# A change to a kernel

A Trainium2 kernel in raw Bass. Each change is traced through the code before it is run; then its result is given, and at the end why.

## The inputs

The reference program's inputs, by name, type and shape:

~~~text
x: float32 [8, 256, 128]
ctx_1024: float32 [8, 256, 128]
mask_BxSxS2_bf1: bool [8, 256, 256]
L0_attn_mem: float32 [64, 128]
L0_attn_wq: float32 [128, 128]
L0_attn_wk: float32 [128, 128]
L0_attn_wv: float32 [128, 128]
L0_attn_wo: float32 [128, 128]
L0_attn_w1: float32 [512, 128]
L0_attn_b1: float32 [512]
L0_attn_w2: float32 [128, 512]
L0_attn_b2: float32 [128]
L0_attn_lin1: float32 [128, 128]
L0_attn_lin2: float32 [128, 128]
L0_attn_alpha: float32 []
L0_attn_theta: float32 []
L0_xattn_wq: float32 [128, 128]
L0_xattn_bq: float32 [128]
L0_xattn_wk: float32 [128, 128]
L0_xattn_bk: float32 [128]
L0_xattn_wv: float32 [128, 128]
L0_xattn_bv: float32 [128]
L0_xattn_wo: float32 [128, 128]
L0_xattn_bo: float32 [128]
L0_ffn_router_w: float32 [8, 128]
L0_ffn_w1: float32 [8, 128, 512]
L0_ffn_w2: float32 [8, 512, 128]
L1_attn_W_Q: float32 [128, 128]
L1_attn_W_K: float32 [128, 128]
L1_attn_W_V: float32 [128, 128]
L1_xattn_igate_w: float32 [8, 384]
L1_xattn_igate_b: float32 [8]
L1_xattn_fgate_w: float32 [8, 384]
L1_xattn_fgate_b: float32 [8]
L1_xattn_out_w: float32 [128]
L1_ffn_gate_w: float32 [8, 128]
L1_ffn_gate_b: float32 [8]
L1_ffn_expert_w: float32 [8, 128, 128]
L1_ffn_expert_b: float32 [8, 128]
~~~

## The kernel

This version passes the check below. Parts that the changes do not touch are left out, as marked.

~~~python
from contextlib import ExitStack
import concourse.bass as bass
from concourse import mybir
F32 = mybir.dt.float32
BF16 = mybir.dt.bfloat16
U8 = mybir.dt.uint8
U32 = mybir.dt.uint32
ALU = mybir.AluOpType
ACT = mybir.ActivationFunctionType
AX = mybir.AxisListType
P = 128
B, S, D = 8, 256, 128
NB = 2
STEPS = B // NB
T = NB * S
NC = T // P
QC = S // P
M = 64
KW = M + S
HID = 512
FC = HID // P
H0, DH0 = 4, 32
WIN = 64
KB = P + WIN
H1, DH1 = 16, 8
E = 8
CAP = int(1.25 * B * S * 2 / E) + 1
H2, DH2 = 8, 16
EPS = 1e-5
NEG = -float(2 ** 100)
TERMS = [(0, 0), (0, 1), (0, 2), (1, 0), (1, 1), (2, 0)]
class Signal:
    def __init__(self, sem, per=1, primed=0):
        self.sem, self.per, self.primed = sem, per, primed
    def at(self, step, n=None):
        return self.sem, step * self.per + (self.per if n is None else n) + self.primed
    def before(self, step):
        return self.sem, step * self.per + self.primed
    def prime(self, eng):
        eng.sem_inc(self.sem, self.primed)
def wait_apart(eng, passed, sem, value):
    eng.wait_ge(sem, value)
    eng.sem_inc(passed.sem, 1)
class Chain:
    def __init__(self, eng, links, step):
        self.eng, self.links, self.step, self.n = eng, links, step, 0
    def link(self, ins, apart=None):
        self.n += 1
        ins.then_inc(self.links.sem, 1)
        if apart:
            wait_apart(self.eng, apart, *self.links.at(self.step, self.n))
        else:
            self.eng.wait_ge(*self.links.at(self.step, self.n))
    def close(self):
        assert self.n == self.links.per, (self.links.sem, self.n)
def decoder_kernel(nc, a, out, parts_dram):
    with ExitStack() as ctx:
        def sb(name, shape, dt=F32, scope=ctx):
            return scope.enter_context(nc.sbuf_tensor(name, shape, dt))
        def signal(name, per=1, primed=0):
            return Signal(ctx.enter_context(nc.semaphore(name)), per, primed)
        bank = [ctx.enter_context(nc.psum_tensor(f"bank{i}", [P, 512], F32)) for i in range(8)]
        square = ["L0_attn_wqT", "L0_attn_wkT", "L0_attn_wvT", "L0_attn_woT", "L0_attn_lin1T", "L0_attn_lin2T",
                  "L0_xattn_wqT", "L0_xattn_wkT", "L0_xattn_wvT", "L0_xattn_woT",
                  "L1_attn_W_Q", "L1_attn_W_K", "L1_attn_W_V"]
# ... lines 66 to 103 left out
        eps = sb("eps", [P, 1])
        vT_all = sb("vT_all", [P, STEPS * T])
        hT = sb("hT", [P, FC, T + M])
        load_w = signal("load_w", 16)
        passed = signal("passed")
        const_ready = signal("const_ready")
        zeros_made = signal("zeros_made", 6)
# ... lines 111 to 113 left out
        xin_loaded = signal("xin_loaded", 16)
        xtok_loaded = signal("xtok_loaded", 16)
        mem_qk = signal("mem_qk")
        mem_q_done = signal("mem_q_done")
# ... lines 118 to 124 left out
        NU = NB * QC + 1
# ... lines 126 to 142 left out
        zd_ready = signal("zd_ready", NC + 1, primed=1)
# ... lines 144 to 147 left out
        grads_ready = signal("grads_ready", NC + 1, primed=1)
        grads_added = signal("grads_added", 1, primed=1)
        dve_a = signal("dve_a", 2 * NU + 1 + 3 * (NC + 1))
        act_a = signal("act_a", NC + 1)
        upd_pe = signal("upd_pe")
        upd_dve = signal("upd_dve")
        updated = signal("updated")
        q_stack = sb("q_stack", [P, H1 // 2, T], BF16)
        k_stack = sb("k_stack", [P, H1 // 2, 2, T], BF16)
        v_aug = sb("v_aug", [P, NC, H1, 32])
        neg_max = sb("neg_max", [96, S], BF16)
        seen = sb("seen", [P, E])
# ... lines 160 to 166 left out
        x_in_used = signal("x_in_used", primed=1)
        ctx_used = signal("ctx_used", primed=1)
# ... lines 169 to 176 left out
        merged_tr = signal("merged_tr")
        LN = 6
        var_ready = signal("var_ready", LN)
        rstd_ready = signal("rstd_ready", LN)
        x_norm = signal("x_norm", LN * NC)
# ... lines 182 to 190 left out
        q_parts_ready = signal("q_parts_ready", 3)
        k_saved = signal("k_saved", 16)
        q_saved = [signal(f"q_saved{j}", 16) for j in range(3)]
        q_stacked = signal("q_stacked", 16 * 12)
        k_stacked = signal("k_stacked", 16 * 12)
        v_aug_ready = signal("v_aug_ready")
        XU = NB * H1
# ... lines 198 to 203 left out
        G = 4
# ... lines 205 to 241 left out
        MU = NB * H2
        DEEP = 3
# ... lines 244 to 252 left out
        fl_ready = signal("fl_ready")
        fmax_ready = signal("fmax_ready")
        fe_ready = signal("fe_ready")
        FU = NC * 2
        f_ready = signal("f_ready", FU)
        f_act = signal("f_act", FU, primed=1)
        f_added = signal("f_added", FU, primed=1)
        out_saved = signal("out_saved", 16, primed=16)
        fb_ready = signal("fb_ready")
        dve_b = signal("dve_b", 90)
        pool_b = signal("pool_b", 2)
        scope_a = ExitStack()
        xin = sb("xin", [P, NB, KW], scope=scope_a)
        xtok = sb("xtok", [P, NC + 1, P], scope=scope_a)
        qT_mem = sb("qT_mem", [P, M], scope=scope_a)
# ... lines 268 to 295 left out
        X = sb("X", [P, NC, P], scope=scope_b)
        XT = sb("XT", [P, T], scope=scope_b)
        Y = sb("Y", [P, NC, P], scope=scope_b)
        R = sb("R", [P, NC, P], scope=scope_b)
        bn = sb("bn", [P, NC, 6], scope=scope_b)
        mv = sb("mv", [P, NC, 2], scope=scope_b)
        deviation = sb("deviation", [P, NC], scope=scope_b)
        rstd = sb("rstd", [P, NC], scope=scope_b)
# ... lines 304 to 329 left out
        fgate = sb("fgate", [P, NB, E], scope=scope_b)
# ... lines 331 to 365 left out
        cT = sb("cT", [P, 2, 4, S + P], scope=stage)
        o5 = add_q[:].rearrange("p (b g) s -> p b g s", b=NB)
        den = sb("den", [P, NC, H2], scope=stage)
        hh = o_tok[:].rearrange("p c (h d) -> p c h d", d=DH2)
        hm = sb("hm", [P, 2, NC * H2], scope=stage)
        hrs = sb("hrs", [P, NC * H2], scope=stage)
        gl_act = cT[:].rearrange("p g j s -> p (g j s)")[:, 0:1024].rearrange("p (n f) -> p n f", n=2)
        stage.close()
        stage = ExitStack()
        fb_row = sb("fb_row", [1, 1, E * P], scope=stage)
# ... lines 376 to 380 left out
        def s_banks(u):
            return (bank[5], bank[6]) if u % 2 == 0 else (bank[0], bank[2])
        v_banks = (bank[4], bank[7])
        mlp_banks = (bank[5], bank[6], bank[3], bank[4])
        def zd_banks(c):
            return ((bank[5], bank[6]), (bank[4], bank[2]), (bank[7], bank[1]))[c % 3]
        def q_bank(b, h):
            return bank[4 + h % 4] if b == 0 else bank[4 + h % 2]
        def m_banks(n):
            return ((bank[4], bank[6]), (bank[5], bank[7]), (bank[0], bank[1]))[n % DEEP]
        def k_bank(b, h):
            return bank[6 + h % 2] if b == 0 else bank[4 + h % 4]
        loads_w = [(w[n][:], a[n]) for n in square] + [
            (w1T[:], a["L0_attn_w1T"]), (w2[:], a["L0_attn_w2"]),
            (w2T[:], a["L0_attn_w2T"].rearrange("(k p) d -> p k d", p=P)),
            (b1[:], a["L0_attn_b1_cols"]),
            (b2[:], a["L0_attn_b2"].unsqueeze(1)),
            (b1_rows[:], a["L0_attn_b1"].partition_broadcast(P)),
            (rate[:, 0:1], a["L0_attn_alpha"].partition_broadcast(P)),
            (rate[:, 1:2], a["L0_attn_theta"].partition_broadcast(P)),
            (xtok[0:M, NC, :], a["L0_attn_mem"]),
            (xin[:, 0, 0:M], a["L0_attn_memT"]),
            (xin[:, 1, 0:M], a["L0_attn_memT"]),
        ]
        late_w = [
            (router[:], a["L0_ffn_router_wT"]),
# ... lines 407 to 420 left out
                late_w.append((gates_b[r, :], a[f"L1_xattn_{gate_name}_b"].unsqueeze(1)))
                late_w.append((gates_w[:, b, :, r], a[f"L1_xattn_{gate_name}_wT"].rearrange("(j p) e -> p j e", p=P)))
        late_loaded = signal("late_loaded")
        def of_heads(n, part, s):
            return parts_dram[n, part].rearrange("(p s d) t -> s d p t", s=2, d=DH1)[s]
        @block.sync
        def _(sp):
            out_saved.prime(sp)
            for dst, src in loads_w:
                sp.dma_start(dst, src).then_inc(load_w.sem, 16)
            with sp.Fori(0, STEPS) as i:
                sp.wait_ge(*zd_ready.before(i))
                sp.dma_start(xin[:, :, M:KW], a["xT"][:, bass.ds(i * T, T)].rearrange("d (b t) -> d b t", b=NB)).then_inc(xin_loaded.sem, 16)
                sp.wait_ge(*grads_ready.before(i))
                sp.dma_start(xtok[:, 0:NC, :], a["x"].rearrange("b s d -> (b s) d")[bass.ds(i * T, T), :].rearrange("(c p) d -> p c d", p=P)).then_inc(xtok_loaded.sem, 16)
            sp.wait_ge(*updated.at(0))
            def load(i):
                rows = bass.ds(i * T, T)
                sp.wait_ge(*x_in_used.before(i))
                sp.dma_start(xT_in[:], a["xT"][:, rows]).then_inc(b_x_loaded.sem, 16)
                sp.dma_start(x_in[:], a["x"].rearrange("b s d -> (b s) d")[rows, :].rearrange("(c p) d -> p c d", p=P)).then_inc(b_x_loaded.sem, 16)
                sp.wait_ge(*ctx_used.before(i))
                sp.dma_start(ctxT[:], a["ctxT"][:, rows]).then_inc(b_ctx_loaded.sem, 16)
                sp.dma_start(ctx_tok[:], a["ctx_1024"].rearrange("b s d -> (b s) d")[rows, :].rearrange("(c p) d -> p c d", p=P)).then_inc(b_ctx_loaded.sem, 16)
                sp.dma_start(mask_q[:], a["mask_BxSxS2_bf1"].rearrange("b q k -> (b q) k")[rows, :].rearrange("(c p) k -> p c k", p=P)).then_inc(b_ctx_loaded.sem, 16)
                sp.dma_start(mask_k[:], a["maskT"].rearrange("b k q -> (b k) q")[rows, :].rearrange("(c p) q -> p c q", p=P)).then_inc(b_ctx_loaded.sem, 16)
                for h in range(H2):
                    r = slice(DH2 * h, DH2 * h + DH2)
                    sp.dma_start(kpad2[r, h, :], a["ctxT"][r, rows]).then_inc(b_ctx_loaded.sem, 16)
            def stack(i):
                sp.wait_ge(*k_parts_ready.at(i))
                sp.dma_start(parts_dram[0].rearrange("j d t -> d j t"), k_parts[:]).then_inc(k_saved.sem, 16)
                sp.wait_ge(*k_saved.at(i))
                for s in range(2):
                    for r, (_, part) in enumerate(TERMS):
                        sp.dma_start(k_stack[64 * s + DH1 * r:64 * s + DH1 * (r + 1), :, s, :], of_heads(0, part, s)).then_inc(k_stacked.sem, 16)
                for j in range(3):
                    sp.wait_ge(*q_parts_ready.at(i, j + 1))
                    sp.dma_start(parts_dram[1, j], q_parts[:, j, :]).then_inc(q_saved[j].sem, 16)
                for j in range(3):
                    sp.wait_ge(*q_saved[j].at(i))
                    for r in [r for r, term in enumerate(TERMS) if term[0] == j]:
                        for s in range(2):
                            sp.dma_start(q_stack[64 * s + DH1 * r:64 * s + DH1 * (r + 1)], of_heads(1, j, s)).then_inc(q_stacked.sem, 16)
            def save(i):
                sp.wait_ge(*x_norm.at(i))
                sp.dma_start(out.rearrange("b s d -> (b s) d")[bass.ds(i * T, T), :].rearrange("(c p) d -> p c d", p=P), Y[:]).then_inc(out_saved.sem, 16)
            load(0)
            with sp.Fori(0, STEPS - 1) as i:
                stack(i)
                load(i + 1)
                save(i)
            stack(STEPS - 1)
            save(STEPS - 1)
            sp.wait_ge(*out_saved.before(STEPS))
        @block.gpsimd
        def _(pool):
            bias_summed.prime(pool)
            def select(made, tile, op, fill, base, pattern, channel):
                made.link(pool.affine_select(out=tile, in_=tile, compare_op=op, fill=fill, base=base,
                                             pattern=pattern, channel_multiplier=channel))
# ... lines 482 to 528 left out
            with pool.Fori(0, STEPS) as i:
# ... lines 530 to 532 left out
                pool_chain.link(pool.tensor_copy(k_parts[:, 1, :], kr))
                pool.tensor_tensor(k_parts[:, 2, :], kr, k_parts[:, 1, :], ALU.subtract).then_inc(k_parts_ready.sem, 1)
                wait_apart(pool, passed, *b_ctx_loaded.at(i))
                pool.tensor_scalar(add_q[:], mask_q[:], -1.0, -NEG, ALU.add, ALU.mult)
                pool.tensor_scalar(add_k[:], mask_k[:], -1.0, -NEG, ALU.add, ALU.mult).then_inc(masks_ready.sem, 1)
                pool.wait_ge(*x_norm.at(i, NC))
                pool.tensor_tensor(R[:], X[:], x_bo_rows[:].unsqueeze(1).to_broadcast([P, NC, P]), ALU.add).then_inc(x_plus.sem, 1)
                pool.wait_ge(*x_norm.at(i, 2 * NC))
                pool.tensor_tensor(R[:], X[:], X[:], ALU.add).then_inc(x_twice.sem, 1)
                pool.tensor_scalar(v2_aug[:, :, :, 0:DH2], ctx_tok[:].rearrange("p c (h d) -> p c h d", h=H2), float(DH2) ** -0.5, None, ALU.mult).then_inc(v2_ready.sem, 1)
                pool_chain.close()
        @block.tensor
        def _(pe):
            for primed in (grads_ready, zd_ready):
                primed.prime(pe)
            pe.wait_ge(load_w.sem, 16 * len(loads_w))
            pe.wait_ge(*const_ready.at(0))
            pe.matmul(bank[1][:, 0:M], w["L0_attn_wqT"][:], xin[:, 0, 0:M], start=True, stop=True)
            pe.matmul(bank[1][:, M:2 * M], w["L0_attn_wkT"][:], xin[:, 0, 0:M], start=True, stop=True).then_inc(mem_qk.sem, 1)
            pe.wait_ge(*mem_q_done.at(0))
            pe.wait_ge(*mem_k_done.at(0))
            with pe.Fori(0, STEPS) as i:
                pe.wait_ge(*xin_loaded.at(i))
                pe.matmul(bank[5][:], w["L0_attn_wqT"][:], xin[:, :, M:KW], start=True, stop=True)
                pe.matmul(bank[6][:], w["L0_attn_wkT"][:], xin[:, :, M:KW], start=True, stop=True).then_inc(qk_ready.sem, 1)
                for b in range(NB):
                    for j, (k0, n) in enumerate([(0, P), (P, P), (2 * P, M)]):
# ... lines 560 to 565 left out
                def scores(u):
                    b, c = units[u]
                    if u >= 2:
                        pe.wait_ge(*max_a.at(i, u - 1))
                    for h in range(H0):
                        dst = s_banks(u)[h // 2]
                        col = (h % 2) * KB
                        if c is None:
                            last = pe.matmul(dst[0:M, col:col + M], qT_mem[:], kpad[:, h, 0, 0:M], start=True, stop=True)
                        else:
                            last = pe.matmul(dst[:, col:col + KB], qT[:, b * S + c * P:b * S + (c + 1) * P],
                                             kpad[:, h, b, c * P:c * P + KB], start=True, stop=True)
                    last.then_inc(scores_a.sem, 1)
                def transposes(u):
                    b, c = units[u]
                    if u == 0:
                        pe.wait_ge(*v_copied.at(i))
                    else:
                        pe.wait_ge(*pTa_copied.at(i, u))
                        pe.wait_ge(*pTb_copied.at(i, u))
                    wait_apart(pe, passed, *norm_a.at(i, u + 1))
                    s = u % 2
                    for h in range(H0):
                        if c is None:
                            last = pe.transpose(bank[3][0:M, h * P:h * P + M], probs[0:M, s, h, 0:M], ident[0:M, 0:M])
                        else:
                            pe.transpose(bank[3][:, h * P:(h + 1) * P], probs[:, s, h, 0:P], ident[:])
                            last = pe.transpose(bank[4][0:WIN, h * P:(h + 1) * P], probs[:, s, h, P:KB], ident[:])
                    last.then_inc(pT_a.sem, 1)
                def outputs(u):
                    b, c = units[u]
                    s = u % 2
                    pe.wait_ge(*pTb_copied.at(i, u + 1))
                    wait_apart(pe, passed, *pTa_copied.at(i, u + 1))
                    for h in range(H0):
                        r = slice(DH0 * h, DH0 * h + DH0)
                        if c is None:
                            last = pe.matmul(bank[1][r, 0:M], vtok[0:M, 0, 0, r], probsT_a[0:M, s, h * P:h * P + M], start=True, stop=True)
                        else:
                            dst = bank[7][r, (b * QC + c) * P:(b * QC + c + 1) * P]
                            pe.matmul(dst, vtok[:, b, c, r], probsT_a[:, s, h * P:(h + 1) * P], start=True, stop=False)
                            last = pe.matmul(dst, vtok[0:WIN, b, c + 1, r], probsT_b[:, s, h * P:(h + 1) * P], start=False, stop=True)
                    last.then_inc(pv_a.sem, 1)
# ... lines 609 to 614 left out
                        scores(u + 2)
                    transposes(u)
                    outputs(u)
                pe.wait_ge(*max_a.at(i))
                for k in range(FC):
                    pe.matmul(mlp_banks[k][:], w1T[:, k * P:(k + 1) * P], xin[:, :, M:KW], start=True, stop=True).then_inc(zT_a.sem, 1)
                pe.wait_ge(*oT_copied.at(i))
                pe.matmul(bank[0][:], w["L0_attn_woT"][:], oT[:, 0:T], start=True, stop=True).then_inc(swa_ready.sem, 1)
# ... lines 623 to 638 left out
                def z_and_dh(c):
                    n = P if c < NC else M
                    zb, db = zd_banks(c)
                    if c >= 3:
                        pe.wait_ge(*dz_ready.at(i, c - 2))
                    x_c = xin[:, c // QC, M + (c % QC) * P:M + (c % QC + 1) * P] if c < NC else xin[:, 0, 0:M]
                    pe.matmul(zb[0:n], x_c, w1T[:], start=True, stop=True)
                    pe.matmul(db[0:n], eT[:, c * P:c * P + n], w2[:], start=True, stop=True).then_inc(zd_ready.sem, 1)
# ... lines 647 to 662 left out
                last = pe.transpose(bank[4][:, k * P:(k + 1) * P], grad2[:, k * P:(k + 1) * P], ident[:])
            last.then_inc(upd_pe.sem, 1)
            pe.wait_ge(*updated.at(0))
            pe.wait_ge(*fb_ready.at(0))
            pe.wait_ge(late_loaded.sem, 16 * len(late_w))
            with pe.Fori(0, STEPS) as i:
                def x_transpose(n):
                    for c in range(NC):
                        pe.wait_ge(*x_norm.at(i, (n - 1) * NC + c + 1))
                        last = pe.transpose(bank[7][:, c * P:(c + 1) * P], X[:, c, :], ident[:])
                    last.then_inc(x_tr.sem, 1)
                    pe.wait_ge(*xt_ready.at(i, n))
# ... lines 675 to 700 left out
                def scores_q(b, h):
                    n = b * H1 + h
                    if b == 0 and h >= 4:
                        pe.wait_ge(*s_read.at(i, n - 3))
                    if b > 0 and h >= 2:
                        pe.wait_ge(*s_read.at(i, n - 1))
                    for c in range(QC):
                        last = pe.matmul(q_bank(b, h)[:, c * S:(c + 1) * S],
                                         q_stack[:, h // 2, b * S + c * P:b * S + (c + 1) * P],
                                         k_stack[:, h // 2, h % 2, b * S:(b + 1) * S], start=True, stop=True)
                    last.then_inc(s_ready.sem, 1)
                def maxima_T(b):
                    pe.wait_ge(*s_read.at(i, (b + 1) * H1))
                    for c in range(QC):
                        last = pe.transpose(bank[3][0:H1, c * P:(c + 1) * P], mx[:, c, :], ident[:])
                    last.then_inc(mx_tr.sem, 1)
# ... lines 717 to 729 left out
                def values(b, g):
                    pe.wait_ge(*exp_ready.at(i, b * H1 + 4 * g + 4))
                    for c in range(QC):
                        for j in range(4):
                            last = pe.matmul(bank[g // 2][32 * j:32 * j + 32, (g % 2) * S:(g % 2 + 1) * S],
                                             v_aug[:, b * QC + c, 4 * g + j, :], pT[:, g % 2, j, c, :],
                                             start=(c == 0), stop=(c == QC - 1))
                    last.then_inc(pv_ready.sem, 1)
                def outputs_T(b):
                    pe.wait_ge(*o_copied.at(i, 2 * b + 2))
                    if b > 0:
                        pe.wait_ge(*o_tok_ready.at(i, b))
                    for g in range(G):
                        for c in range(QC):
                            last = pe.transpose(bank[2 + c][:, g * P:(g + 1) * P], o_heads[:, g, c * P:(c + 1) * P], ident[:])
                    last.then_inc(o_tr.sem, 1)
# ... lines 746 to 779 left out
                def up(n):
                    e, k = n // FC, n % FC
                    if n >= 4:
                        pe.wait_ge(*he_ready.at(i, n - 3))
                    pe.matmul(bank[4 + n % 4][:], moe_w1[:, e, k * P:(k + 1) * P], XT[:], start=True, stop=True).then_inc(up_ready.sem, 1)
                def down(e):
                    pe.wait_ge(*he_ready.at(i, (e + 1) * FC))
                    if e >= 2:
                        pe.wait_ge(*down_added.at(i, e - 1))
                    for c in range(NC):
                        for k in range(FC):
                            last = pe.matmul(bank[2 + e % 2][:, c * P:(c + 1) * P], he[:, e % 2, k, c * P:(c + 1) * P],
                                             moe_w2[:, e, k, :], start=(k == 0), stop=(k == FC - 1))
                    last.then_inc(down_ready.sem, 1)
# ... lines 794 to 836 left out
                def gate_products(j):
                    for b in range(NB):
                        last = pe.matmul(bank[0][0:32 + NB * H2, 0:S], gates_w[:, b, j, :], (XT if j == 0 else ctxT)[:, b * S:(b + 1) * S],
                                         start=(j == 1 and b == 0), stop=(j == 0 and b == NB - 1))
                    return last
# ... lines 842 to 847 left out
                GR = NB * H2
# ... lines 849 to 868 left out
                def mixed(n):
                    b, g = n // 2, n % 2
                    pe.wait_ge(*c_ready.at(i, 4 * n + 4))
                    for c, lo, q0, width in ((0, 0, 0, S), (1, S, P, P)):
                        for j in range(4):
                            last = pe.matmul(bank[2 + b][32 * j:32 * j + 32, g * S + q0:g * S + q0 + width],
                                             v2_aug[:, b * QC + c, 4 * g + j, :], cT[:, g, j, lo:lo + width],
                                             start=(c == 0), stop=(c == 1))
                    last.then_inc(pv2_ready.sem, 1)
# ... lines 878 to 888 left out
                            last = pe.transpose(bank[b][:, (c * 2 + g) * P:(c * 2 + g + 1) * P], o5[:, b, g, c * P:(c + 1) * P], ident[:])
                last.then_inc(o5_tr.sem, 1)
                x_transpose(5)
                pe.wait_ge(*rep_ready.at(i))
                for b in range(NB):
                    last = pe.matmul(bank[0][:, b * E:(b + 1) * E], pooled_rep[:, b, :], ffn_gw[:], start=True, stop=True)
                last.then_inc(fl_ready.sem, 1)
                for n in range(FU):
                    c, half = n // 2, n % 2
                    if n >= 4:
                        pe.wait_ge(*f_act.at(i, n - 3))
                    pe.matmul(bank[4 + n % 4][:], XT[:, c * P:(c + 1) * P], ffn_w[:, half * 512:(half + 1) * 512], start=True, stop=False)
                    pe.matmul(bank[4 + n % 4][:], row_sel[:], fb_parts[:, half * 512:(half + 1) * 512], start=False, stop=True).then_inc(f_ready.sem, 1)
        @block.scalar
        def _(act):
            f_act.prime(act)
            act.wait_ge(*sums_zero.at(0))
            for dst, src in late_w:
                act.dma_start(dst, src).then_inc(late_loaded.sem, 16)
            act.wait_ge(*mem_qk.at(0))
            act.copy(qT_mem[:], bank[1][:, 0:M]).then_inc(mem_q_done.sem, 1)
            with act.Fori(0, STEPS) as i:
                act.wait_ge(*qk_ready.at(i))
                act.copy(qT[:], bank[5][:]).then_inc(q_copied.sem, 1)
                for h in range(2, H0):
                    r = slice(DH0 * h, DH0 * h + DH0)
# ... lines 915 to 919 left out
                def exponentials(u):
                    n, keys, s = (M, M, u % 2) if units[u][1] is None else (P, KB, u % 2)
                    act.wait_ge(*max_a.at(i, u + 1))
                    for h in range(H0):
                        last = act.activation(probs[0:n, s, h, 0:keys], probs[0:n, s, h, 0:keys], ACT.Exp,
                                              bias=stats[0:n, s, 4 + h:5 + h], scale=float(DH0) ** -0.5,
                                              accum_out=stats[0:n, s, 8 + h:9 + h])
                    last.then_inc(exp_a.sem, 1)
# ... lines 928 to 954 left out
                for c in range(NC + 1):
# ... lines 956 to 959 left out
                    chain.link(act.activation(sg[0:n, s], zt[0:n, s], ACT.Tanh, scale=0.5))
                    act.activation(sg[0:n, s], sg[0:n, s], ACT.Copy, scale=0.5, bias=0.5).then_inc(sg_ready.sem, 1)
                chain.close()
            with act.Fori(0, STEPS) as i:
                def root(n):
                    act.wait_ge(*var_ready.at(i, n))
                    act.activation(deviation[:], mv[:, :, 1], ACT.Sqrt, bias=eps[:, 0:1]).then_inc(rstd_ready.sem, 1)
                def x_copy(n):
                    root(n)
                    act.wait_ge(*x_tr.at(i, n))
                    act.copy(XT[:], bank[7][:]).then_inc(xt_ready.sem, 1)
# ... lines 971 to 978 left out
                act.activation(g1[:], bank[3][:], ACT.Tanh, scale=0.5).then_inc(g_ready.sem, 1)
                act.wait_ge(*lin_ready.at(i))
                act.activation(g2[:], bank[4][:], ACT.Tanh, scale=0.5).then_inc(g_ready.sem, 1)
                act.wait_ge(*k_parts_ready.at(i))
                x_copy(1)
                for b in range(NB):
                    for h in range(H1):
# ... lines 986 to 1047 left out
                act.activation(fe[:], fl[:], ACT.Exp).then_inc(fe_ready.sem, 1)
                for n in range(FU):
                    act.wait_ge(*f_ready.at(i, n + 1))
                    if n >= 2:
                        act.wait_ge(*f_added.at(i, n - 1))
                    act.activation(gl_act[:, n % 2], bank[4 + n % 4][:], ACT.Gelu).then_inc(f_act.sem, 1)
                root(6)
        @block.vector
        def _(dve):
            for primed in (grads_added, f_added, x_in_used, ctx_used):
                primed.prime(dve)
            for t in (gates_w, dz_sum, e_sum, grad1, grad2):
                last = dve.memset(t[:], 0.0)
# ... lines 1061 to 1088 left out
                def normalise(u):
                    n, keys, s = (M, M, u % 2) if units[u][1] is None else (P, KB, u % 2)
                    dve.wait_ge(*exp_a.at(i, u + 1))
                    chain.link(dve.reciprocal(stats[0:n, s, 12:16], stats[0:n, s, 8:12]))
                    dve.tensor_tensor(probs[0:n, s, :, 0:keys], probs[0:n, s, :, 0:keys],
                                      stats[0:n, s, 12:16].unsqueeze(2).to_broadcast([n, H0, keys]), ALU.mult).then_inc(norm_a.sem, 1)
# ... lines 1095 to 1115 left out
                def biased(c):
                    n, s = (P if c < NC else M), c % 2
                    dve.wait_ge(*zd_ready.at(i, c + 1))
                    dve.tensor_tensor(zt[0:n, s], zd_banks(c)[0][0:n], b1_rows[0:n], ALU.add).then_inc(z_biased.sem, 1)
# ... lines 1120 to 1154 left out
            pro.link(dve.tensor_copy(fb_m[:], fb_row[:, 0]))
            dve.tensor_copy(fb_parts[32:33, :], fb_m[:])
            dve.tensor_tensor(fb_parts[64:65, :], fb_row[:, 0], fb_m[:], ALU.subtract).then_inc(fb_ready.sem, 1)
            with dve.Fori(0, STEPS) as i:
                chain = Chain(dve, dve_b, i)
                def layernorm(n, dst):
                    for c in range(NC):
                        last = dve.bn_stats(bn[:, c, :], R[:, c, :])
                    chain.link(last, passed)
                    for c in range(NC):
                        last = dve.bn_aggr(mv[:, c, :], bn[:, c, :])
                    last.then_inc(var_ready.sem, 1)
                    dve.wait_ge(*rstd_ready.at(i, n))
                    chain.link(dve.reciprocal(rstd[:], deviation[:]))
                    for c in range(NC):
                        dve.tensor_scalar(dst[:, c, :], R[:, c, :], mv[:, c, 0:1], rstd[:, c:c + 1], ALU.subtract, ALU.mult).then_inc(x_norm.sem, 1)
                dve.wait_ge(*v_b.at(i))
                dve.tensor_tensor(v_aug[:, :, :, 0:DH1], bank[0][:].rearrange("p (c h d) -> p c h d", c=NC, h=H1),
                                  x_bv_rows[:].rearrange("p (h d) -> p h d", h=H1).unsqueeze(1).to_broadcast([P, NC, H1, DH1]), ALU.add).then_inc(v_aug_ready.sem, 1)
                dve.wait_ge(*out_mem.at(i))
                dve.tensor_scalar(memT[:], bank[2][:], b2_new[:, 0:1], None, ALU.add).then_inc(memT_ready.sem, 1)
                dve.wait_ge(*g_ready.at(i, 1))
                dve.scalar_tensor_tensor(g1[:], g1[:], 1.0, vT_all[:, bass.ds(i * T, T)], ALU.add, ALU.mult)
                dve.wait_ge(*g_ready.at(i))
                chain.link(dve.scalar_tensor_tensor(g2[:], g2[:], 1.0, memT[:], ALU.add, ALU.mult))
                dve.tensor_tensor(g1[:], g1[:], g2[:], ALU.add).then_inc(merged.sem, 1)
                dve.wait_ge(*merged_tr.at(i))
                r_done = dve.scalar_tensor_tensor(R[:], bank[5][:].rearrange("p (c d) -> p c d", c=NC), 0.5, x_in[:], ALU.mult, ALU.add)
                r_done.then_inc(x_in_used.sem, 1)
                dve.wait_ge(*x_in_used.at(i))
                layernorm(1, X)
                dve.wait_ge(*q_b.at(i))
# ... lines 1187 to 1277 left out
                GR = NB * H2
# ... lines 1279 to 1345 left out
                chain.link(dve.tensor_reduce(fs[:, 0, :], fgate[:], AX.X, ALU.add))
                chain.link(dve.reciprocal(fs[:, 1, :], fs[:, 0, :]))
                chain.link(dve.tensor_tensor(fgate[:], fgate[:], fs[:, 1, :].unsqueeze(2).to_broadcast([P, NB, E]), ALU.mult))
                for n in range(FU):
                    c, half = n // 2, n % 2
                    b = c // QC
                    dve.wait_ge(*f_act.at(i, n + 1))
                    for j in range(4):
                        e = 4 * half + j
                        first = n % 2 == 0 and j == 0
                        ins = dve.scalar_tensor_tensor(R[:, c, :], gl_act[:, n % 2, j * P:(j + 1) * P], fgate[:, b, e:e + 1],
                                                       X[:, c, :] if first else R[:, c, :], ALU.mult, ALU.add)
                        if j < 3:
                            chain.link(ins)
                    ins.then_inc(f_added.sem, 1)
                    dve.wait_ge(*f_added.at(i, n + 1))
                dve.wait_ge(*out_saved.before(i))
                layernorm(6, Y)
                chain.close()
_TRANSPOSED = {"L0_attn_" + n + "T": "L0_attn_" + n for n in ("wq", "wk", "wv", "wo", "lin1", "lin2", "w1", "w2", "mem")}
_TRANSPOSED.update({"L0_xattn_" + n + "T": "L0_xattn_" + n for n in ("wq", "wk", "wv", "wo")})
_TRANSPOSED.update({"L0_ffn_router_wT": "L0_ffn_router_w", "L1_xattn_igate_wT": "L1_xattn_igate_w",
                    "L1_xattn_fgate_wT": "L1_xattn_fgate_w", "L1_ffn_gate_wT": "L1_ffn_gate_w"})
_PLAIN = ["x", "ctx_1024", "mask_BxSxS2_bf1", "L0_attn_mem", "L0_attn_w2", "L0_attn_b1", "L0_attn_b2",
# ... lines 1370 to 1372 left out
def kernel(**inputs):
# ... lines 1374 to 1389 left out
    for name, value in laid.items():
        value = _np.ascontiguousarray(value)
        arrays[f"in_{name}_dram"] = value
        args[name] = nc.dram_tensor(f"in_{name}_dram", value.shape, _mybir.dt.from_np(value.dtype), kind="ExternalInput").ap()
    out = nc.dram_tensor("out_0_dram", (B, S, D), _mybir.dt.float32, kind="ExternalOutput").ap()
    parts_dram = nc.dram_tensor("parts_dram", (2, 3, D, T), _mybir.dt.bfloat16, kind="Internal").ap()
# ... lines 1396 to 1399 left out
~~~

## The check

Each version is built for the chip and then run in the instruction-level simulator with its race detector on. The run must end, and the outputs must be finite and agree with the reference within bounds. A version can fail by a data race, a semaphore race, a deadlock, NaN or inf, wrong values, a read of memory that it has not written, or a refusal by the build. The simulator fills memory that was never written with NaN and refuses most reads of bytes that still belong to an earlier tile. The race detector takes semaphore waits and drains, with what follows from them, as order. Queue order serves between TensorE's matmuls and transposes, except in the row-tile case below; on another engine it does not order a compute instruction's write after an earlier compute instruction's read, whatever the distance. It also counts as data races, when nothing orders them, two engines on one PSUM bank and 32-partition quadrant, reads included; two matmuls from different row tiles of one tiling mode into one bank and quadrant; and two Pool instructions in which different Q7 cores both read or both write the same 16 partitions, the cores being counted from each operand's start partition. A wait on an engine's compute instruction covers its earlier compute instructions. Most reads of SBUF or PSUM bytes last written under another tensor's name are refused, padding included.

## Change 1, to the kernel above

~~~diff
--- before.py
+++ after.py
@@ -51,6 +51,12 @@
             wait_apart(self.eng, apart, *self.links.at(self.step, self.n))
         else:
             self.eng.wait_ge(*self.links.at(self.step, self.n))
+    def mark(self, ins):
+        self.n += 1
+        ins.then_inc(self.links.sem, 1)
+        return self.n
+    def wait(self, n):
+        self.eng.wait_ge(*self.links.at(self.step, n))
     def close(self):
         assert self.n == self.links.per, (self.links.sem, self.n)
 def decoder_kernel(nc, a, out, parts_dram):
@@ -104,7 +110,8 @@
         eps = sb("eps", [P, 1])
         vT_all = sb("vT_all", [P, STEPS * T])
         hT = sb("hT", [P, FC, T + M])
-        load_w = signal("load_w", 16)
+        first_loaded = signal("first_loaded")
+        load_w = signal("load_w")
         passed = signal("passed")
         const_ready = signal("const_ready")
         zeros_made = signal("zeros_made", 6)
@@ -152,8 +159,9 @@
         upd_pe = signal("upd_pe")
         upd_dve = signal("upd_dve")
         updated = signal("updated")
-        q_stack = sb("q_stack", [P, H1 // 2, T], BF16)
-        k_stack = sb("k_stack", [P, H1 // 2, 2, T], BF16)
+        SR = 2 * DH1 * len(TERMS)
+        q_stack = sb("q_stack", [SR, H1 // 2, T], BF16)
+        k_stack = sb("k_stack", [SR, H1 // 2, 2, T], BF16)
         v_aug = sb("v_aug", [P, NC, H1, 32])
         neg_max = sb("neg_max", [96, S], BF16)
         seen = sb("seen", [P, E])
@@ -191,7 +199,7 @@
         q_parts_ready = signal("q_parts_ready", 3)
         k_saved = signal("k_saved", 16)
         q_saved = [signal(f"q_saved{j}", 16) for j in range(3)]
-        q_stacked = signal("q_stacked", 16 * 12)
+        q_stacked = signal("q_stacked", 16 * len(TERMS))
         k_stacked = signal("k_stacked", 16 * 12)
         v_aug_ready = signal("v_aug_ready")
         XU = NB * H1
@@ -253,13 +261,16 @@
         fl_ready = signal("fl_ready")
         fmax_ready = signal("fmax_ready")
         fe_ready = signal("fe_ready")
-        FU = NC * 2
+        f_units = [(2 * cc + c, half) for cc in range(NC // 2) for half in range(2) for c in range(2)]
+        FU = len(f_units)
         f_ready = signal("f_ready", FU)
         f_act = signal("f_act", FU, primed=1)
-        f_added = signal("f_added", FU, primed=1)
-        out_saved = signal("out_saved", 16, primed=16)
+        f_added = signal("f_added", FU // 2)
+        out_saved = signal("out_saved", 16, primed=32)
         fb_ready = signal("fb_ready")
-        dve_b = signal("dve_b", 90)
+        r_zero = signal("r_zero")
+        dve_last = signal("dve_last", 2)
+        dve_b = signal("dve_b", 94)
         pool_b = signal("pool_b", 2)
         scope_a = ExitStack()
         xin = sb("xin", [P, NB, KW], scope=scope_a)
@@ -369,7 +380,7 @@
         hh = o_tok[:].rearrange("p c (h d) -> p c h d", d=DH2)
         hm = sb("hm", [P, 2, NC * H2], scope=stage)
         hrs = sb("hrs", [P, NC * H2], scope=stage)
-        gl_act = cT[:].rearrange("p g j s -> p (g j s)")[:, 0:1024].rearrange("p (n f) -> p n f", n=2)
+        gl_act = cT[:].rearrange("p g j s -> p (g j s)")[:, 0:2048].rearrange("p (n f) -> p n f", n=4)
         stage.close()
         stage = ExitStack()
         fb_row = sb("fb_row", [1, 1, E * P], scope=stage)
@@ -390,7 +401,11 @@
             return ((bank[4], bank[6]), (bank[5], bank[7]), (bank[0], bank[1]))[n % DEEP]
         def k_bank(b, h):
             return bank[6 + h % 2] if b == 0 else bank[4 + h % 4]
-        loads_w = [(w[n][:], a[n]) for n in square] + [
+        first_w = [(w[n][:], a[n]) for n in square[:3]] + [
+            (xin[:, 0, 0:M], a["L0_attn_memT"]),
+            (xin[:, 1, 0:M], a["L0_attn_memT"]),
+        ]
+        loads_w = [(w[n][:], a[n]) for n in square[3:]] + [
             (w1T[:], a["L0_attn_w1T"]), (w2[:], a["L0_attn_w2"]),
             (w2T[:], a["L0_attn_w2T"].rearrange("(k p) d -> p k d", p=P)),
             (b1[:], a["L0_attn_b1_cols"]),
@@ -399,8 +414,6 @@
             (rate[:, 0:1], a["L0_attn_alpha"].partition_broadcast(P)),
             (rate[:, 1:2], a["L0_attn_theta"].partition_broadcast(P)),
             (xtok[0:M, NC, :], a["L0_attn_mem"]),
-            (xin[:, 0, 0:M], a["L0_attn_memT"]),
-            (xin[:, 1, 0:M], a["L0_attn_memT"]),
         ]
         late_w = [
             (router[:], a["L0_ffn_router_wT"]),
@@ -421,18 +434,26 @@
                 late_w.append((gates_b[r, :], a[f"L1_xattn_{gate_name}_b"].unsqueeze(1)))
                 late_w.append((gates_w[:, b, :, r], a[f"L1_xattn_{gate_name}_wT"].rearrange("(j p) e -> p j e", p=P)))
         late_loaded = signal("late_loaded")
-        def of_heads(n, part, s):
-            return parts_dram[n, part].rearrange("(p s d) t -> s d p t", s=2, d=DH1)[s]
+        def of_heads(n, part):
+            return parts_dram[n, part].rearrange("(p f) t -> f p t", f=2 * DH1)
         @block.sync
         def _(sp):
             out_saved.prime(sp)
+            for dst, src in first_w:
+                sp.dma_start(dst, src).then_inc(first_loaded.sem, 16)
+            def load_xin(i):
+                sp.dma_start(xin[:, :, M:KW], a["xT"][:, bass.ds(i * T, T)].rearrange("d (b t) -> d b t", b=NB)).then_inc(xin_loaded.sem, 16)
+            def load_xtok(i):
+                sp.dma_start(xtok[:, 0:NC, :], a["x"].rearrange("b s d -> (b s) d")[bass.ds(i * T, T), :].rearrange("(c p) d -> p c d", p=P)).then_inc(xtok_loaded.sem, 16)
+            load_xin(0)
             for dst, src in loads_w:
                 sp.dma_start(dst, src).then_inc(load_w.sem, 16)
-            with sp.Fori(0, STEPS) as i:
-                sp.wait_ge(*zd_ready.before(i))
-                sp.dma_start(xin[:, :, M:KW], a["xT"][:, bass.ds(i * T, T)].rearrange("d (b t) -> d b t", b=NB)).then_inc(xin_loaded.sem, 16)
-                sp.wait_ge(*grads_ready.before(i))
-                sp.dma_start(xtok[:, 0:NC, :], a["x"].rearrange("b s d -> (b s) d")[bass.ds(i * T, T), :].rearrange("(c p) d -> p c d", p=P)).then_inc(xtok_loaded.sem, 16)
+            load_xtok(0)
+            with sp.Fori(0, STEPS - 1) as i:
+                sp.wait_ge(*zd_ready.at(i))
+                load_xin(i + 1)
+                sp.wait_ge(*grads_ready.at(i))
+                load_xtok(i + 1)
             sp.wait_ge(*updated.at(0))
             def load(i):
                 rows = bass.ds(i * T, T)
@@ -453,17 +474,17 @@
                 sp.wait_ge(*k_saved.at(i))
                 for s in range(2):
                     for r, (_, part) in enumerate(TERMS):
-                        sp.dma_start(k_stack[64 * s + DH1 * r:64 * s + DH1 * (r + 1), :, s, :], of_heads(0, part, s)).then_inc(k_stacked.sem, 16)
+                        lo = (2 * r + s) * DH1
+                        sp.dma_start(k_stack[lo:lo + DH1, :, s, :], of_heads(0, part)[DH1 * s:DH1 * (s + 1)]).then_inc(k_stacked.sem, 16)
                 for j in range(3):
                     sp.wait_ge(*q_parts_ready.at(i, j + 1))
                     sp.dma_start(parts_dram[1, j], q_parts[:, j, :]).then_inc(q_saved[j].sem, 16)
                 for j in range(3):
                     sp.wait_ge(*q_saved[j].at(i))
                     for r in [r for r, term in enumerate(TERMS) if term[0] == j]:
-                        for s in range(2):
-                            sp.dma_start(q_stack[64 * s + DH1 * r:64 * s + DH1 * (r + 1)], of_heads(1, j, s)).then_inc(q_stacked.sem, 16)
+                        sp.dma_start(q_stack[2 * DH1 * r:2 * DH1 * (r + 1)], of_heads(1, j)).then_inc(q_stacked.sem, 16)
             def save(i):
-                sp.wait_ge(*x_norm.at(i))
+                sp.wait_ge(*x_norm.at(i + 1, NC))
                 sp.dma_start(out.rearrange("b s d -> (b s) d")[bass.ds(i * T, T), :].rearrange("(c p) d -> p c d", p=P), Y[:]).then_inc(out_saved.sem, 16)
             load(0)
             with sp.Fori(0, STEPS - 1) as i:
@@ -535,9 +556,9 @@
                 wait_apart(pool, passed, *b_ctx_loaded.at(i))
                 pool.tensor_scalar(add_q[:], mask_q[:], -1.0, -NEG, ALU.add, ALU.mult)
                 pool.tensor_scalar(add_k[:], mask_k[:], -1.0, -NEG, ALU.add, ALU.mult).then_inc(masks_ready.sem, 1)
-                pool.wait_ge(*x_norm.at(i, NC))
+                pool.wait_ge(*x_norm.at(i, 2 * NC))
                 pool.tensor_tensor(R[:], X[:], x_bo_rows[:].unsqueeze(1).to_broadcast([P, NC, P]), ALU.add).then_inc(x_plus.sem, 1)
-                pool.wait_ge(*x_norm.at(i, 2 * NC))
+                pool.wait_ge(*x_norm.at(i, 3 * NC))
                 pool.tensor_tensor(R[:], X[:], X[:], ALU.add).then_inc(x_twice.sem, 1)
                 pool.tensor_scalar(v2_aug[:, :, :, 0:DH2], ctx_tok[:].rearrange("p c (h d) -> p c h d", h=H2), float(DH2) ** -0.5, None, ALU.mult).then_inc(v2_ready.sem, 1)
                 pool_chain.close()
@@ -545,12 +566,12 @@
         def _(pe):
             for primed in (grads_ready, zd_ready):
                 primed.prime(pe)
-            pe.wait_ge(load_w.sem, 16 * len(loads_w))
-            pe.wait_ge(*const_ready.at(0))
+            pe.wait_ge(first_loaded.sem, 16 * len(first_w))
             pe.matmul(bank[1][:, 0:M], w["L0_attn_wqT"][:], xin[:, 0, 0:M], start=True, stop=True)
             pe.matmul(bank[1][:, M:2 * M], w["L0_attn_wkT"][:], xin[:, 0, 0:M], start=True, stop=True).then_inc(mem_qk.sem, 1)
             pe.wait_ge(*mem_q_done.at(0))
             pe.wait_ge(*mem_k_done.at(0))
+            pe.wait_ge(*const_ready.at(0))
             with pe.Fori(0, STEPS) as i:
                 pe.wait_ge(*xin_loaded.at(i))
                 pe.matmul(bank[5][:], w["L0_attn_wqT"][:], xin[:, :, M:KW], start=True, stop=True)
@@ -615,6 +636,7 @@
                         scores(u + 2)
                     transposes(u)
                     outputs(u)
+                pe.wait_ge(load_w.sem, 16 * len(loads_w))
                 pe.wait_ge(*max_a.at(i))
                 for k in range(FC):
                     pe.matmul(mlp_banks[k][:], w1T[:, k * P:(k + 1) * P], xin[:, :, M:KW], start=True, stop=True).then_inc(zT_a.sem, 1)
@@ -663,12 +685,11 @@
                 last = pe.transpose(bank[4][:, k * P:(k + 1) * P], grad2[:, k * P:(k + 1) * P], ident[:])
             last.then_inc(upd_pe.sem, 1)
             pe.wait_ge(*updated.at(0))
-            pe.wait_ge(*fb_ready.at(0))
             pe.wait_ge(late_loaded.sem, 16 * len(late_w))
             with pe.Fori(0, STEPS) as i:
                 def x_transpose(n):
                     for c in range(NC):
-                        pe.wait_ge(*x_norm.at(i, (n - 1) * NC + c + 1))
+                        pe.wait_ge(*x_norm.at(i, n * NC + c + 1))
                         last = pe.transpose(bank[7][:, c * P:(c + 1) * P], X[:, c, :], ident[:])
                     last.then_inc(x_tr.sem, 1)
                     pe.wait_ge(*xt_ready.at(i, n))
@@ -889,12 +910,12 @@
                             last = pe.transpose(bank[b][:, (c * 2 + g) * P:(c * 2 + g + 1) * P], o5[:, b, g, c * P:(c + 1) * P], ident[:])
                 last.then_inc(o5_tr.sem, 1)
                 x_transpose(5)
+                pe.wait_ge(*fb_ready.at(0))
                 pe.wait_ge(*rep_ready.at(i))
                 for b in range(NB):
                     last = pe.matmul(bank[0][:, b * E:(b + 1) * E], pooled_rep[:, b, :], ffn_gw[:], start=True, stop=True)
                 last.then_inc(fl_ready.sem, 1)
-                for n in range(FU):
-                    c, half = n // 2, n % 2
+                for n, (c, half) in enumerate(f_units):
                     if n >= 4:
                         pe.wait_ge(*f_act.at(i, n - 3))
                     pe.matmul(bank[4 + n % 4][:], XT[:, c * P:(c + 1) * P], ffn_w[:, half * 512:(half + 1) * 512], start=True, stop=False)
@@ -902,11 +923,11 @@
         @block.scalar
         def _(act):
             f_act.prime(act)
+            act.wait_ge(*mem_qk.at(0))
+            act.copy(qT_mem[:], bank[1][:, 0:M]).then_inc(mem_q_done.sem, 1)
             act.wait_ge(*sums_zero.at(0))
             for dst, src in late_w:
                 act.dma_start(dst, src).then_inc(late_loaded.sem, 16)
-            act.wait_ge(*mem_qk.at(0))
-            act.copy(qT_mem[:], bank[1][:, 0:M]).then_inc(mem_q_done.sem, 1)
             with act.Fori(0, STEPS) as i:
                 act.wait_ge(*qk_ready.at(i))
                 act.copy(qT[:], bank[5][:]).then_inc(q_copied.sem, 1)
@@ -960,10 +981,13 @@
                     chain.link(act.activation(sg[0:n, s], zt[0:n, s], ACT.Tanh, scale=0.5))
                     act.activation(sg[0:n, s], sg[0:n, s], ACT.Copy, scale=0.5, bias=0.5).then_inc(sg_ready.sem, 1)
                 chain.close()
+            def roots(i, n):
+                act.wait_ge(*var_ready.at(i, n + 1))
+                act.activation(deviation[:], mv[:, :, 1], ACT.Sqrt, bias=eps[:, 0:1]).then_inc(rstd_ready.sem, 1)
+            act.wait_ge(*fb_ready.at(0))
             with act.Fori(0, STEPS) as i:
                 def root(n):
-                    act.wait_ge(*var_ready.at(i, n))
-                    act.activation(deviation[:], mv[:, :, 1], ACT.Sqrt, bias=eps[:, 0:1]).then_inc(rstd_ready.sem, 1)
+                    roots(i, n)
                 def x_copy(n):
                     root(n)
                     act.wait_ge(*x_tr.at(i, n))
@@ -979,6 +1003,7 @@
                 act.activation(g1[:], bank[3][:], ACT.Tanh, scale=0.5).then_inc(g_ready.sem, 1)
                 act.wait_ge(*lin_ready.at(i))
                 act.activation(g2[:], bank[4][:], ACT.Tanh, scale=0.5).then_inc(g_ready.sem, 1)
+                root(0)
                 act.wait_ge(*k_parts_ready.at(i))
                 x_copy(1)
                 for b in range(NB):
@@ -1048,13 +1073,13 @@
                 act.activation(fe[:], fl[:], ACT.Exp).then_inc(fe_ready.sem, 1)
                 for n in range(FU):
                     act.wait_ge(*f_ready.at(i, n + 1))
-                    if n >= 2:
-                        act.wait_ge(*f_added.at(i, n - 1))
-                    act.activation(gl_act[:, n % 2], bank[4 + n % 4][:], ACT.Gelu).then_inc(f_act.sem, 1)
-                root(6)
+                    if n >= 4:
+                        act.wait_ge(*f_added.at(i, n // 2 - 1))
+                    act.activation(gl_act[:, n % 4], bank[4 + n % 4][:], ACT.Gelu).then_inc(f_act.sem, 1)
+            roots(STEPS, 0)
         @block.vector
         def _(dve):
-            for primed in (grads_added, f_added, x_in_used, ctx_used):
+            for primed in (grads_added, x_in_used, ctx_used):
                 primed.prime(dve)
             for t in (gates_w, dz_sum, e_sum, grad1, grad2):
                 last = dve.memset(t[:], 0.0)
@@ -1155,19 +1180,26 @@
             pro.link(dve.tensor_copy(fb_m[:], fb_row[:, 0]))
             dve.tensor_copy(fb_parts[32:33, :], fb_m[:])
             dve.tensor_tensor(fb_parts[64:65, :], fb_row[:, 0], fb_m[:], ALU.subtract).then_inc(fb_ready.sem, 1)
+            def statistics(chain):
+                for c in range(NC):
+                    last = dve.bn_stats(bn[:, c, :], R[:, c, :])
+                chain.link(last, passed)
+                for c in range(NC):
+                    last = dve.bn_aggr(mv[:, c, :], bn[:, c, :])
+                last.then_inc(var_ready.sem, 1)
+            def normalised(chain, i, n, dst):
+                dve.wait_ge(*rstd_ready.at(i, n + 1))
+                chain.link(dve.reciprocal(rstd[:], deviation[:]))
+                for c in range(NC):
+                    dve.tensor_scalar(dst[:, c, :], R[:, c, :], mv[:, c, 0:1], rstd[:, c:c + 1], ALU.subtract, ALU.mult).then_inc(x_norm.sem, 1)
+            dve.memset(R[:], 0.0).then_inc(r_zero.sem, 1)
+            dve.wait_ge(*r_zero.at(0))
             with dve.Fori(0, STEPS) as i:
                 chain = Chain(dve, dve_b, i)
                 def layernorm(n, dst):
-                    for c in range(NC):
-                        last = dve.bn_stats(bn[:, c, :], R[:, c, :])
-                    chain.link(last, passed)
-                    for c in range(NC):
-                        last = dve.bn_aggr(mv[:, c, :], bn[:, c, :])
-                    last.then_inc(var_ready.sem, 1)
-                    dve.wait_ge(*rstd_ready.at(i, n))
-                    chain.link(dve.reciprocal(rstd[:], deviation[:]))
-                    for c in range(NC):
-                        dve.tensor_scalar(dst[:, c, :], R[:, c, :], mv[:, c, 0:1], rstd[:, c:c + 1], ALU.subtract, ALU.mult).then_inc(x_norm.sem, 1)
+                    statistics(chain)
+                    normalised(chain, i, n, dst)
+                statistics(chain)
                 dve.wait_ge(*v_b.at(i))
                 dve.tensor_tensor(v_aug[:, :, :, 0:DH1], bank[0][:].rearrange("p (c h d) -> p c h d", c=NC, h=H1),
                                   x_bv_rows[:].rearrange("p (h d) -> p h d", h=H1).unsqueeze(1).to_broadcast([P, NC, H1, DH1]), ALU.add).then_inc(v_aug_ready.sem, 1)
@@ -1178,6 +1210,9 @@
                 dve.wait_ge(*g_ready.at(i))
                 chain.link(dve.scalar_tensor_tensor(g2[:], g2[:], 1.0, memT[:], ALU.add, ALU.mult))
                 dve.tensor_tensor(g1[:], g1[:], g2[:], ALU.add).then_inc(merged.sem, 1)
+                dve.wait_ge(out_saved.sem, 16 * i + 16)
+                normalised(chain, i, 0, Y)
+                dve.wait_ge(*x_norm.at(i, NC))
                 dve.wait_ge(*merged_tr.at(i))
                 r_done = dve.scalar_tensor_tensor(R[:], bank[5][:].rearrange("p (c d) -> p c d", c=NC), 0.5, x_in[:], ALU.mult, ALU.add)
                 r_done.then_inc(x_in_used.sem, 1)
@@ -1346,22 +1381,26 @@
                 chain.link(dve.tensor_reduce(fs[:, 0, :], fgate[:], AX.X, ALU.add))
                 chain.link(dve.reciprocal(fs[:, 1, :], fs[:, 0, :]))
                 chain.link(dve.tensor_tensor(fgate[:], fgate[:], fs[:, 1, :].unsqueeze(2).to_broadcast([P, NB, E]), ALU.mult))
-                for n in range(FU):
-                    c, half = n // 2, n % 2
-                    b = c // QC
-                    dve.wait_ge(*f_act.at(i, n + 1))
+                for n in range(0, FU, 2):
+                    dve.wait_ge(*f_act.at(i, n + 2))
+                    marks = [None, None]
                     for j in range(4):
-                        e = 4 * half + j
-                        first = n % 2 == 0 and j == 0
-                        ins = dve.scalar_tensor_tensor(R[:, c, :], gl_act[:, n % 2, j * P:(j + 1) * P], fgate[:, b, e:e + 1],
-                                                       X[:, c, :] if first else R[:, c, :], ALU.mult, ALU.add)
-                        if j < 3:
-                            chain.link(ins)
+                        for u in range(2):
+                            c, half = f_units[n + u]
+                            e = 4 * half + j
+                            if j > 0:
+                                chain.wait(marks[u])
+                            ins = dve.scalar_tensor_tensor(R[:, c, :], gl_act[:, (n + u) % 4, j * P:(j + 1) * P], fgate[:, c // QC, e:e + 1],
+                                                           X[:, c, :] if e == 0 else R[:, c, :], ALU.mult, ALU.add)
+                            if j < 3 or u == 0:
+                                marks[u] = chain.mark(ins)
                     ins.then_inc(f_added.sem, 1)
-                    dve.wait_ge(*f_added.at(i, n + 1))
-                dve.wait_ge(*out_saved.before(i))
-                layernorm(6, Y)
+                    dve.wait_ge(*f_added.at(i, n // 2 + 1))
                 chain.close()
+            chain = Chain(dve, dve_last, 0)
+            dve.wait_ge(out_saved.sem, 16 * STEPS + 16)
+            statistics(chain)
+            normalised(chain, STEPS, 0, Y)
 _TRANSPOSED = {"L0_attn_" + n + "T": "L0_attn_" + n for n in ("wq", "wk", "wv", "wo", "lin1", "lin2", "w1", "w2", "mem")}
 _TRANSPOSED.update({"L0_xattn_" + n + "T": "L0_xattn_" + n for n in ("wq", "wk", "wv", "wo")})
 _TRANSPOSED.update({"L0_ffn_router_wT": "L0_ffn_router_w", "L1_xattn_igate_wT": "L1_xattn_igate_w",
~~~

### Trace

1. Hunks in order.
- Chain gains `mark` and `wait`.
- `first_loaded` is split from `load_w`.
- q_stack and k_stack shrink to SR = 96 rows, and q_stacked to 16*6.
- FFN units are reordered and f_added halves. out_saved is primed to 32. r_zero and dve_last are new, and dve_b is 94.
- gl_act grows to 4 slots over cT.
- `of_heads` is regrouped.
- SP issues first_w, load_xin(0), loads_w and load_xtok(0), then loops three trips. Its stack DMAs change.
- `save(i)` waits for the next step's first NC x_norm.
- Pool's x_norm counts move up by NC.
- PE moves the waits for const_ready, load_w and fb_ready, and renumbers x_transpose.
- ACT moves qT_mem up, waits fb_ready, adds `roots` and `root(0)`, and drops `root(6)`.
- DVE zeroes R, runs the last normalisation one step late, and interleaves FFN adds.

2. First loads. `first_w` has 5 entries, so PE waits for 80. The two bank[1] matmuls read wqT, wkT and xin[:, 0, 0:M], all in first_w, and wvT is `square[2]`. These matmuls need no identity, and const_ready is waited before the loop. w1T, the first later weight in print, is read after `pe.wait_ge(load_w.sem, 16 * len(loads_w))`. The b1_rows read follows zd_ready, which PE increments after that wait. Both sums are full totals, so partial DMA increments cannot satisfy them.

3. ACT start. Can the new order deadlock? mem_qk needs only first_loaded, and qT_mem needs only bank[1]. sums_zero is still waited before late_w. No cycle shows.

4. SP loop. Old trip i waited zd_ready.before(i) = 5i+1. New trip i waits zd_ready.at(i) = 5i+6 and loads i+1, the same value. The last trip, i=2, loads step 3. load_xin(0) writes columns M:KW, apart from first_w's 0:M. grads_ready shifts identically.

5. Stacks. D index = 16p + f, f = 8s + d, so f selects the head of a pair. q_stack[16r:16r+16] receives [16, 8, T], matching its shape. For k, lo = 8(2r+s), so r=0 gives rows 0 and 8, and r=5 gives 80 and 88, ending at 96. Each k slice sits opposite q's part for its head. The q loop issues 3+2+1 = 6 DMAs, matching q_stacked. The matmul contracts all 96 rows, so the other head's rows in k_stack must be zero. The old layout needed that too. The zeroing lines are left out; no unseen form is assumed.

6. Deferred norm counts. Statistics at the loop top plus layernorms 1 to 5 make 6 var_ready, 6 rstd_ready and 24 x_norm per step. `roots(i, n)` waits var_ready at n+1, matching rstd_ready's n+1. X from layernorm 1 occupies x_norm 5 to 8. x_transpose(1) waits 4+c+1, Pool waits 8, and then 12 for layernorm 2. The final pass brings var_ready to 25 and x_norm to 100. `roots(STEPS, 0)` waits 25, and save(3) waits 4*24+4 = 100.

7. out_saved. Primed to 32. DVE at i=0 needs 16 and at i=1 needs 32. At i=2 it needs 48, meaning save(0) finished before Y is overwritten. At i=3 it needs 64, and the tail needs 80, after saves 0, 1 and 2. SP ends at 4*16+32 = 96. Step 0's first Y comes from zeroed R, giving var 0 and root of eps, and is never saved. save(0) waits x_norm 28, which is step 1's Y. Each save is issued after DVE passed a wait covering the previous one, so increments do not mix.

8. Deadlock through save(i). SP trip i does load(i+1) before save(i), so step i+1's inputs are there. DVE's Y normalisation needs v_b, out_mem, g_ready, out_saved (for step i+1 only up to save(i-1)) and rstd_ready. ACT runs `root(0)` before `act.wait_ge(*k_parts_ready.at(i))`. The stack DMAs of i+1 come after save(i), and the printed consumers are the scores, after layernorm 1. No cycle closes.

9. R, mv, deviation. `dve.wait_ge(*r_zero.at(0))` orders memset and statistics. Later statistics follow the f_added wait on all adds. R is overwritten after x_norm.at(i, NC), so the Y reads are done. ACT's read of mv is covered by rstd_ready, and DVE's read of deviation is followed by a link wait before the next var_ready. Layernorm 5's own reads of mv reach DVE's next bn_aggr through x_norm, PE, f_ready and f_act. These close.

10. FFN. f_units is (0,0),(1,0),(0,1),(1,1),(2,0),(3,0),(2,1),(3,1), so FU=8 and f_added counts 4 per step. ACT n=4 and n=5 wait 1, and n=6 and n=7 wait 2: slots 0 and 1 were read by pair 0, slots 2 and 3 by pair 1. DVE waits f_act n+2. For j>0, `chain.wait(marks[u])` guards that R chunk; pair ends wait f_added, so half 1 sees half 0. X is used only at e=0. Marks per pair are 7, or 28 in all against 24 before, giving 90+4 = 94. All increments come from one engine, whose queue the Trainium skill gives as strict FIFO.

11. gl_act. cT holds 2*4*384 = 3072 floats, so 0:2048 fits. The new half covers part of g=1, read by `mixed`; ACT's write follows f_ready, a later PE instruction. The next step's printed cT reads follow c_ready.

12. Dropped `root(6)`. It held ACT until all adds were done. Now ACT may enter step i+1 while DVE reads gl_act for pairs 2 and 3. Could an early ACT write land on those bytes? The g1 and neighbouring allocations are left out, and so are ACT's lines before g1. g2 follows lin_ready; its operand chain passes memT, which DVE writes after statistics. `root(0)` then orders everything after it. For g1 and the lines before it, the printed text shows no overlap, though the suspicion remains open.

13. fb_ready. PE waits for it before reading fb_parts, and ACT before its phase-B loop. DVE raises it without waiting on either's phase-B loop, so nothing circles. R's memset may reuse phase-A bytes; the final consumers there are partly left out.

14. Weighing: every printed count agrees and no printed fault is certain. The riskiest new access is the deferred Y write, closed by `dve.wait_ge(out_saved.sem, 16 * i + 16)`. The residual risk is ACT's earlier entry into the next step, which would be a data race. The forecast is a pass, with moderate confidence.

Verdict before the run: it passes the check (chance of passing: 64 in 100).

### Result

The version passed the check.

## Why change 1 passed

A near version failed with a data race:

~~~text
RaceCondition: Single-core race (core 0)
WRITE(R) without proper synchronization with prior op READ(R) which is DVE instruction #416, but this WRITE is only synchronized with DVE instructions through #415.
Prior Instruction I-2803 : DVE TensorScalarPtr wait:S[dve_b]>=R[DVE_tmp_2800] out=[dt.float32@Y_set:[[512, 128], [1, 128]]] in=[dt.float32@R_set:[[512, 128], [1, 128]], dt.float32@mv_set:[[8, 128], [1, 1]], dt.float32@rstd_set:[[4, 128], [1, 1]]] op0=AluOpType.subtract reverse0=False op1=AluOpType.mult reverse1=False apply_transpose=False is_tensor_scalar_addr=False is_scalar_tensor_tensor=False is_tensor_tensor_scan=False negate_second_output=False  update:S[x_norm]++1
[cut]
~~~

From that version to this one:

~~~diff
--- before.py
+++ after.py
@@ -1213,4 +1213,5 @@
                 dve.wait_ge(out_saved.sem, 16 * i + 16)
                 normalised(chain, i, 0, Y)
+                dve.wait_ge(*x_norm.at(i, NC))
                 dve.wait_ge(*merged_tr.at(i))
                 r_done = dve.scalar_tensor_tensor(R[:], bank[5][:].rearrange("p (c d) -> p c d", c=NC), 0.5, x_in[:], ALU.mult, ALU.add)
~~~

The delicate place is the Y normalisation moved into the next step. `normalised(chain, i, 0, Y)` issues four `dve.tensor_scalar` reads of `R[:, c, :]`, each adding one to x_norm. Shortly after it, `r_done` overwrites all of R from bank[5].

The only other wait between them, `dve.wait_ge(*merged_tr.at(i))`, does not serve. `merged` is incremented before the normalisation is issued, so what PE does after it says nothing about those reads. `dve.wait_ge(*x_norm.at(i, NC))` waits for 24i + 4, the fourth increment of the step, and so covers all four reads.

The near version lacks exactly that line. Its message names a TensorScalarPtr reading R, mv and rstd and writing Y as DVE instruction #416, while the write of R is synchronised only through #415. The read carries the dve_b wait, so it is likely the c = 0 read, right after the reciprocal's link. The writer is likely `r_done`.

The deciding rule comes from the check: outside TensorE, queue order does not order a compute instruction's write after an earlier compute instruction's read. In the kernel before the change, the Y reads ended the step. The next step's g2 link, and the way through `merged` and `merged_tr`, came after them and before R was overwritten.

The trace in hindsight. The forecast was right. Step 9 decided it: it names "R is overwritten after x_norm.at(i, NC), so the Y reads are done", the line the near version lacks. The recount agrees: 24i + 4 for the wait, 25 and 100 at the tail, 48, 64, 80 and 96 for out_saved, and 28 marks against 24 links, giving 94.

Step 14 ranked the Y write against the saves as riskiest; the near run shows the R overwrite was a real danger too.

Steps 5 (zero rows of k_stack), 12 (ACT entering the next step early) and 13 (phase-A bytes) rested on left-out lines. The pass settles them for this simulator run; it settles nothing about the chip.

To carry over. When a block of reads is moved later on a non-TensorE engine, check the next write to the same buffer for a wait, direct or through another engine, on a signal raised by those reads or by a later compute instruction of that engine, or, for a write on that same engine, an explicit drain between them; a wait on a signal that another engine derived from work issued before them does not cover them.
